# DLRM tower with CIN layers: renamed filter, semaphore and DRAM scratch objects, a dropped unused parameter, and a re-staggered start-up sequence on the vector engine

A Trainium2 kernel in raw Bass, reviewed for correctness before it was run.

## The reference

~~~python
import numpy as np
import jax
import jax.numpy as jnp
def _softmax(x, axis=-1):
    return jax.nn.softmax(x, axis=axis)
def _gelu(x):
    return jax.nn.gelu(x, approximate=True)
def _silu(x):
    return jax.nn.silu(x)
def _sigmoid(x):
    return jax.nn.sigmoid(x)
def _layernorm(x, axis=-1, eps=1e-05):
    m = jnp.mean(x, axis=axis, keepdims=True)
    v = jnp.var(x, axis=axis, keepdims=True)
    return (x - m) / jnp.sqrt(v + eps)
def _scatter_add(tgt, idx, src, axis=0):
    return tgt.at[idx].add(src)
def _segment_sum(src, seg, n):
    return jax.ops.segment_sum(src, seg, n)
kernel_name = 'mk_dlrm_tower_d1_rec_r8_c7aa76'
def setup_inputs(seed: int=0):
    np.random.seed(seed)
    _w = jnp.asarray
    def _rec_inputs():
        import jax
        import jax.numpy as jnp
        _tk = jax.random.key(seed)
        dense_ctx = jax.random.normal(jax.random.fold_in(_tk, 190), (1024, 16), jnp.float32)
        ids = jnp.stack([jax.random.randint(jax.random.fold_in(_tk, 200 + f), (1024,), 0, v, jnp.int32) for f, v in enumerate([1000, 125000, 125000, 12500, 1000, 125000, 125000, 1250, 125000, 1000, 125000, 125000, 1250, 1000, 12500, 1000, 1250, 12500, 1250, 1250, 1250, 12500, 1000, 1250, 1000, 1000, 1000, 12500, 1250, 1250, 1250, 12500])], axis=1)
        tbl_0 = 0.05 * jax.random.normal(jax.random.fold_in(_tk, 500 + 0), (1000, 32), jnp.float32)
        tbl_1 = 0.05 * jax.random.normal(jax.random.fold_in(_tk, 500 + 1), (125000, 32), jnp.float32)
        tbl_2 = 0.05 * jax.random.normal(jax.random.fold_in(_tk, 500 + 2), (125000, 32), jnp.float32)
        tbl_3 = 0.05 * jax.random.normal(jax.random.fold_in(_tk, 500 + 3), (12500, 32), jnp.float32)
        tbl_4 = 0.05 * jax.random.normal(jax.random.fold_in(_tk, 500 + 4), (1000, 32), jnp.float32)
        tbl_5 = 0.05 * jax.random.normal(jax.random.fold_in(_tk, 500 + 5), (125000, 32), jnp.float32)
        tbl_6 = 0.05 * jax.random.normal(jax.random.fold_in(_tk, 500 + 6), (125000, 32), jnp.float32)
        tbl_7 = 0.05 * jax.random.normal(jax.random.fold_in(_tk, 500 + 7), (1250, 32), jnp.float32)
        tbl_8 = 0.05 * jax.random.normal(jax.random.fold_in(_tk, 500 + 8), (125000, 32), jnp.float32)
        tbl_9 = 0.05 * jax.random.normal(jax.random.fold_in(_tk, 500 + 9), (1000, 32), jnp.float32)
        tbl_10 = 0.05 * jax.random.normal(jax.random.fold_in(_tk, 500 + 10), (125000, 32), jnp.float32)
        tbl_11 = 0.05 * jax.random.normal(jax.random.fold_in(_tk, 500 + 11), (125000, 32), jnp.float32)
        tbl_12 = 0.05 * jax.random.normal(jax.random.fold_in(_tk, 500 + 12), (1250, 32), jnp.float32)
        tbl_13 = 0.05 * jax.random.normal(jax.random.fold_in(_tk, 500 + 13), (1000, 32), jnp.float32)
        tbl_14 = 0.05 * jax.random.normal(jax.random.fold_in(_tk, 500 + 14), (12500, 32), jnp.float32)
        tbl_15 = 0.05 * jax.random.normal(jax.random.fold_in(_tk, 500 + 15), (1000, 32), jnp.float32)
        tbl_16 = 0.05 * jax.random.normal(jax.random.fold_in(_tk, 500 + 16), (1250, 32), jnp.float32)
        tbl_17 = 0.05 * jax.random.normal(jax.random.fold_in(_tk, 500 + 17), (12500, 32), jnp.float32)
        tbl_18 = 0.05 * jax.random.normal(jax.random.fold_in(_tk, 500 + 18), (1250, 32), jnp.float32)
        tbl_19 = 0.05 * jax.random.normal(jax.random.fold_in(_tk, 500 + 19), (1250, 32), jnp.float32)
        tbl_20 = 0.05 * jax.random.normal(jax.random.fold_in(_tk, 500 + 20), (1250, 32), jnp.float32)
        tbl_21 = 0.05 * jax.random.normal(jax.random.fold_in(_tk, 500 + 21), (12500, 32), jnp.float32)
        tbl_22 = 0.05 * jax.random.normal(jax.random.fold_in(_tk, 500 + 22), (1000, 32), jnp.float32)
        tbl_23 = 0.05 * jax.random.normal(jax.random.fold_in(_tk, 500 + 23), (1250, 32), jnp.float32)
        tbl_24 = 0.05 * jax.random.normal(jax.random.fold_in(_tk, 500 + 24), (1000, 32), jnp.float32)
        tbl_25 = 0.05 * jax.random.normal(jax.random.fold_in(_tk, 500 + 25), (1000, 32), jnp.float32)
        tbl_26 = 0.05 * jax.random.normal(jax.random.fold_in(_tk, 500 + 26), (1000, 32), jnp.float32)
        tbl_27 = 0.05 * jax.random.normal(jax.random.fold_in(_tk, 500 + 27), (12500, 32), jnp.float32)
        tbl_28 = 0.05 * jax.random.normal(jax.random.fold_in(_tk, 500 + 28), (1250, 32), jnp.float32)
        tbl_29 = 0.05 * jax.random.normal(jax.random.fold_in(_tk, 500 + 29), (1250, 32), jnp.float32)
        tbl_30 = 0.05 * jax.random.normal(jax.random.fold_in(_tk, 500 + 30), (1250, 32), jnp.float32)
        tbl_31 = 0.05 * jax.random.normal(jax.random.fold_in(_tk, 500 + 31), (12500, 32), jnp.float32)
        _rk = jax.random.fold_in(_tk, 7)
        W_top1 = 0.0606339 * jax.random.normal(jax.random.fold_in(_tk, 801), (272, 512), jnp.float32)
        W_top2 = 0.0441942 * jax.random.normal(jax.random.fold_in(_tk, 802), (512, 256), jnp.float32)
        W_top3 = 0.0625 * jax.random.normal(jax.random.fold_in(_tk, 803), (256, 1), jnp.float32)
        b_top1 = jnp.zeros((512,), jnp.float32)
        b_top2 = jnp.zeros((256,), jnp.float32)
        return (dense_ctx, ids, tbl_0, tbl_1, tbl_2, tbl_3, tbl_4, tbl_5, tbl_6, tbl_7, tbl_8, tbl_9, tbl_10, tbl_11, tbl_12, tbl_13, tbl_14, tbl_15, tbl_16, tbl_17, tbl_18, tbl_19, tbl_20, tbl_21, tbl_22, tbl_23, tbl_24, tbl_25, tbl_26, tbl_27, tbl_28, tbl_29, tbl_30, tbl_31, W_top1, b_top1, W_top2, b_top2, W_top3)
    dense_ctx, ids, tbl_0, tbl_1, tbl_2, tbl_3, tbl_4, tbl_5, tbl_6, tbl_7, tbl_8, tbl_9, tbl_10, tbl_11, tbl_12, tbl_13, tbl_14, tbl_15, tbl_16, tbl_17, tbl_18, tbl_19, tbl_20, tbl_21, tbl_22, tbl_23, tbl_24, tbl_25, tbl_26, tbl_27, tbl_28, tbl_29, tbl_30, tbl_31, W_top1, b_top1, W_top2, b_top2, W_top3 = _rec_inputs()
    def _L0_rec_setup():
        import jax, jax.numpy as jnp
        import numpy as np
        B, F, D = (512, 32, 32)
        LAYER_SIZE = [128, 128]
        def _cin_forward(inputs, filters):
            x0 = inputs
            prev = inputs
            outs = []
            for W in filters:
                z = jnp.einsum('bhd,bmd->bhmd', x0, prev)
                b, h, m, d = z.shape
                z = z.reshape(b, h * m, d)
                cur = jnp.einsum('bpd,pn->bnd', z, W[0])
                cur = jax.nn.relu(cur)
                prev = cur
                outs.append(cur)
            result = jnp.concatenate(outs, axis=1)
            return jnp.sum(result, axis=-1)
        key = jax.random.key(seed)
        k1, k2, k3 = jax.random.split(key, 3)
        inputs = jax.random.normal(k1, (B, F, D), dtype=jnp.float32)
        field_nums = [F] + LAYER_SIZE
        filter_0 = jax.random.normal(k2, (1, field_nums[0] * field_nums[0], field_nums[1]), dtype=jnp.float32) * 0.05
        filter_1 = jax.random.normal(k3, (1, field_nums[0] * field_nums[1], field_nums[2]), dtype=jnp.float32) * 0.05
        return {'inputs': inputs, 'filter_0': filter_0, 'filter_1': filter_1}
    _L0_rec_all = _L0_rec_setup()
    _L0_rec_in = {k: v for k, v in _L0_rec_all.items() if k in ('filter_0', 'filter_1')}
    del _L0_rec_all
    return {'dense_ctx': dense_ctx, 'ids': ids, 'tbl_0': tbl_0, 'tbl_1': tbl_1, 'tbl_2': tbl_2, 'tbl_3': tbl_3, 'tbl_4': tbl_4, 'tbl_5': tbl_5, 'tbl_6': tbl_6, 'tbl_7': tbl_7, 'tbl_8': tbl_8, 'tbl_9': tbl_9, 'tbl_10': tbl_10, 'tbl_11': tbl_11, 'tbl_12': tbl_12, 'tbl_13': tbl_13, 'tbl_14': tbl_14, 'tbl_15': tbl_15, 'tbl_16': tbl_16, 'tbl_17': tbl_17, 'tbl_18': tbl_18, 'tbl_19': tbl_19, 'tbl_20': tbl_20, 'tbl_21': tbl_21, 'tbl_22': tbl_22, 'tbl_23': tbl_23, 'tbl_24': tbl_24, 'tbl_25': tbl_25, 'tbl_26': tbl_26, 'tbl_27': tbl_27, 'tbl_28': tbl_28, 'tbl_29': tbl_29, 'tbl_30': tbl_30, 'tbl_31': tbl_31, 'W_top1': W_top1, 'b_top1': b_top1, 'W_top2': W_top2, 'b_top2': b_top2, 'W_top3': W_top3, 'L0_rec_filter_0': _L0_rec_in['filter_0'], 'L0_rec_filter_1': _L0_rec_in['filter_1']}
def reference(dense_ctx, ids, tbl_0, tbl_1, tbl_2, tbl_3, tbl_4, tbl_5, tbl_6, tbl_7, tbl_8, tbl_9, tbl_10, tbl_11, tbl_12, tbl_13, tbl_14, tbl_15, tbl_16, tbl_17, tbl_18, tbl_19, tbl_20, tbl_21, tbl_22, tbl_23, tbl_24, tbl_25, tbl_26, tbl_27, tbl_28, tbl_29, tbl_30, tbl_31, W_top1, b_top1, W_top2, b_top2, W_top3, L0_rec_filter_0, L0_rec_filter_1):
    import jax
    import jax.numpy as jnp
    def _L0_rec_ref(inputs, filter_0, filter_1):
        import jax, jax.numpy as jnp
        import numpy as np
        B, F, D = (512, 32, 32)
        LAYER_SIZE = [128, 128]
        def _cin_forward(inputs, filters):
            x0 = inputs
            prev = inputs
            outs = []
            for W in filters:
                z = jnp.einsum('bhd,bmd->bhmd', x0, prev)
                b, h, m, d = z.shape
                z = z.reshape(b, h * m, d)
                cur = jnp.einsum('bpd,pn->bnd', z, W[0])
                cur = jax.nn.relu(cur)
                prev = cur
                outs.append(cur)
            result = jnp.concatenate(outs, axis=1)
            return jnp.sum(result, axis=-1)
        return _cin_forward(inputs, (filter_0, filter_1))
    e = jnp.stack([tbl_0[ids[:, 0]], tbl_1[ids[:, 1]], tbl_2[ids[:, 2]], tbl_3[ids[:, 3]], tbl_4[ids[:, 4]], tbl_5[ids[:, 5]], tbl_6[ids[:, 6]], tbl_7[ids[:, 7]], tbl_8[ids[:, 8]], tbl_9[ids[:, 9]], tbl_10[ids[:, 10]], tbl_11[ids[:, 11]], tbl_12[ids[:, 12]], tbl_13[ids[:, 13]], tbl_14[ids[:, 14]], tbl_15[ids[:, 15]], tbl_16[ids[:, 16]], tbl_17[ids[:, 17]], tbl_18[ids[:, 18]], tbl_19[ids[:, 19]], tbl_20[ids[:, 20]], tbl_21[ids[:, 21]], tbl_22[ids[:, 22]], tbl_23[ids[:, 23]], tbl_24[ids[:, 24]], tbl_25[ids[:, 25]], tbl_26[ids[:, 26]], tbl_27[ids[:, 27]], tbl_28[ids[:, 28]], tbl_29[ids[:, 29]], tbl_30[ids[:, 30]], tbl_31[ids[:, 31]]], axis=1)
    z = _L0_rec_ref(e, L0_rec_filter_0, L0_rec_filter_1)
    z = z.reshape(z.shape[0], -1)
    h = jnp.concatenate([z, dense_ctx], axis=1)
    h = jnp.maximum(h @ W_top1 + b_top1, 0.0)
    h = jnp.maximum(h @ W_top2 + b_top2, 0.0)
    y = h @ W_top3
    return y
_drawn_inputs = setup_inputs
def setup_inputs(seed=0):
    import zlib
    import numpy as np
    out = dict(_drawn_inputs(seed))
    spreads = {'b_top1': (0.0, 0.436), 'b_top2': (0.0, 0.427)}
    factors = {'tbl_0': 5.937,
     'tbl_1': 5.811,
     'tbl_2': 5.743,
     'tbl_3': 6.152,
     'tbl_4': 6.409,
     'tbl_5': 5.885,
     'tbl_6': 5.998,
     'tbl_7': 6.093,
     'tbl_8': 6.172,
     'tbl_9': 5.997,
     'tbl_10': 5.981,
     'tbl_11': 6.311,
     'tbl_12': 5.972,
     'tbl_13': 5.941,
     'tbl_14': 6.063,
     'tbl_15': 5.857,
     'tbl_16': 6.273,
     'tbl_17': 6.343,
     'tbl_18': 6.203,
     'tbl_19': 6.534,
     'tbl_20': 5.996,
     'tbl_21': 6.063,
     'tbl_22': 5.993,
     'tbl_23': 6.246,
     'tbl_24': 6.012,
     'tbl_25': 5.949,
     'tbl_26': 5.854,
     'tbl_27': 6.259,
     'tbl_28': 6.161,
     'tbl_29': 6.179,
     'tbl_30': 6.196,
     'tbl_31': 5.768,
     'L0_rec_filter_1': 8.0}
    for name, (base, spread) in spreads.items():
        noise = np.random.default_rng([zlib.crc32(name.encode()), seed]).standard_normal(out[name].shape)
        drawn = base * np.exp(spread * noise) if base else spread * noise
        out[name] = jnp.asarray(drawn.astype(out[name].dtype))
    for name, factor in factors.items():
        out[name] = (out[name] * factor).astype(out[name].dtype)
    return out
~~~

## The kernel before

This version passed the check below.

Parts that the change does not touch are left out, as marked.

~~~python
import concourse.bass as bass
from concourse import mybir
from contextlib import ExitStack
BATCH, FIELDS, WIDTH, MAPS = 1024, 32, 32, 128
DENSE, HID1, HID2 = 16, 512, 256
P = 128
BATCH_TILES = BATCH // P
TILES = 4
GROUPS_OF_BT = WIDTH // TILES
GROUPS = BATCH_TILES * GROUPS_OF_BT
COLS = TILES * P
DIST = P // FIELDS
BLOCKS = 5
FULL = BLOCKS - 1
UNIT_H = COLS // MAPS
FILLS = FIELDS // UNIT_H
SLOTS = TILES * FILLS
FIRST_EARLY = 23
EARLY_FIELDS = GROUPS_OF_BT * TILES - FIRST_EARLY + 1
V_RING, S_RING = 2, 4
RING = V_RING + S_RING
OWNER = "XSVSSVSV"
DVE_UNITS = OWNER.count("V") * UNIT_H
ACT_BANKS = FILLS - OWNER.count("V")
FOLD_BANKS = OWNER.count("S")
FOLDS = TILES * 3 + 1
CONTRACT_AT = [8, 12, 19, 24, 25]
TURN_AT = 16
BLOCK_HIGH_AFTER = [30, 4, 12, 17]
FIELDS_AFTER, LAST_HIGH_AFTER, MAPS_AFTER = 6, 19, 25
EARLY_AFTER, TURNED_AFTER = 11, 17
PAIRS_AFTER = [29, 2, 10, 15, 18]
BLOCK_LOW_AFTER = [31, 5, 13, 18]
LAST_LOW_AFTER, SPLIT_AFTER, POOL_MAPS_AFTER = 21, 26, 2
LANES_AFTER, LANES_SUM_AFTER, TOTAL_AFTER, POOL_TOTAL_AFTER = 7, 13, 23, 23
HALF_FOLD_AFTER = [2, 5, 10, 15]
HALF_TURN_AT, HALF_COPY_AFTER = 21, 26
# ... lines 38 to 43 left out
def split_used(G, t):
    return G * BLOCKS + (t - 1 if t >= 2 else t + 2 - BLOCKS)
def positive(count):
    return not isinstance(count, int) or count > 0
def dlrm_tower(nc, dense, ids, tables, w_top1, b_top1, w_top2, b_top2, w_top3, filter0, filter1, out):
    fp32, fp32r, int32 = mybir.dt.float32, mybir.dt.float32r, mybir.dt.int32
    ALU, ACT, AX = mybir.AluOpType, mybir.ActivationFunctionType, mybir.AxisListType
    with ExitStack() as ctx:
        def sb(name, shape, dt=fp32):
            return ctx.enter_context(nc.sbuf_tensor(name, shape, dt))
        def pb(name, dt=fp32):
            return ctx.enter_context(nc.psum_tensor(name, [P, COLS], dt))
        def sem(name):
            return ctx.enter_context(nc.semaphore(name))
        identity = sb("identity", [P, P])
        field_match = sb("field_match", [P, FIELDS])
        split_high = sb("split_high", [P, FULL, MAPS], fp32r)
        split_low = sb("split_low", [P, FULL, MAPS], fp32r)
        last_filter = sb("last_filter", [P, MAPS], fp32r)
        takes_high = sb("takes_high", [P, 1])
        takes_low = sb("takes_low", [P, 1])
        filter1_full = sb("filter1_full", [P, FIELDS * MAPS])
        filter1_high = sb("filter1_high", [P, FIELDS * MAPS], fp32r)
        filter1_low = sb("filter1_low", [P, FIELDS * MAPS], fp32r)
        top1 = sb("top1", [P, 3, HID1])
        top2 = sb("top2", [P, HID1 // P, HID2])
        top3 = sb("top3", [P, HID2 // P])
        bias1 = sb("bias1", [P, HID1 // P])
        bias2 = sb("bias2", [P, HID2 // P])
        ids_all = sb("ids_all", [P, BATCH_TILES, FIELDS], int32)
        ids_now = sb("ids_now", [P, FIELDS], int32)
        gathered = sb("gathered", [P, FIELDS, WIDTH])
        embedded = sb("embedded", [P, FIELDS, BATCH_TILES * WIDTH])
# ... lines 77 to 112 left out
        y_row = pooled1[0:1, :]
        inner = [pb(f"inner{i}") for i in range(RING)]
        maps_sum = pb("maps_sum")
        turned = [pb("turned"), maps_sum]
        ids_loaded = sem("ids_loaded")
        filter0_loaded = sem("filter0_loaded")
        filter1_loaded = sem("filter1_loaded")
        top_loaded = sem("top_loaded")
        rows_gathered = sem("rows_gathered")
        embedded_ready = sem("embedded_ready")
        stored = sem("stored")
        identity_blank = sem("identity_blank")
        identity_ready = sem("identity_ready")
        match_ready = sem("match_ready")
        blanks_ready = sem("blanks_ready")
        pair_filter_ready = sem("pair_filter_ready")
        high_ready = sem("high_ready")
        low_ready = sem("low_ready")
        ids_ready = sem("ids_ready")
        fields_ready = sem("fields_ready")
        early_ready = sem("early_ready")
        fields_turned = sem("fields_turned")
        turned_copied = sem("turned_copied")
        turned_stored = sem("turned_stored")
        repeated_loaded = sem("repeated_loaded")
        moved_loaded = [sem(f"moved_loaded{t}") for t in range(BLOCKS)]
        pairs_ready = sem("pairs_ready")
        block_high_ready = sem("block_high_ready")
        block_low_ready = sem("block_low_ready")
        last_high_ready = sem("last_high_ready")
        last_low_ready = sem("last_low_ready")
# ... lines 144 to 163 left out
        def load_pairs(queue):
            def load(block_, first, count, row, apart):
                src = bass.AP(tensor=filter0.tensor, offset=row * MAPS,
                              ap=[[(FIELDS + 1) * MAPS, count], [apart * MAPS, 2], [1, MAPS]])
                queue.dma_start(pair_both[first:first + count, block_, :, :], src).then_inc(filter0_loaded, 16)
            half = FIELDS // 2
            diagonal = bass.AP(tensor=filter0.tensor, offset=0, ap=[[(FIELDS + 1) * MAPS, FIELDS], [1, MAPS]])
            queue.dma_start(pair_both[0:FIELDS, 0, 0, :], diagonal).then_inc(filter0_loaded, 16)
            for s in range(1, half):
                at = s % DIST * FIELDS
                load(s // DIST, at, FIELDS - s, s, (FIELDS - 1) * s)
                i = FIELDS - s
                load(s // DIST, at + i, s, (FIELDS + 1) * i + FIELDS * (s - FIELDS), (FIELDS - 1) * (FIELDS - s))
            for copy in range(4):
                load(FULL, copy * half, half, half, (FIELDS - 1) * half)
        PAIR_LOADS = 1 + 2 * (FIELDS // 2 - 1) + 4
        mlp_steps = [(half, layer, o) for layer, outs in ((1, HID1), (2, HID2)) for half in range(2)
                     for o in range(outs // P)]
        def steps_through(half, layer):
            return max(n + 1 for n, (h, l, _) in enumerate(mlp_steps) if (h, l) == (half, layer))
        spare = nc.dram_tensor("spare", (2, 2 * FIELDS, COLS), fp32, kind="Internal").ap()
        block = ctx.enter_context(nc.Block())
        @block.sync
        def _(sp):
            sp.dma_start(ids_all[:, :, :], ids.rearrange("(t p) f -> p t f", p=P)).then_inc(ids_loaded, 16)
            sp.dma_start(filter1_full[:, :].rearrange("m (h n) -> m h n", h=FIELDS),
                         filter1.rearrange("o (h m) n -> m (o h) n", m=MAPS)).then_inc(filter1_loaded, 16)
            sp.wait_ge(blanks_ready, 2)
            load_pairs(sp)
            sp.wait_ge(blanks_ready, 4)
            for k in range(2):
                sp.dma_start(top1[:, k, :], w_top1[k * P:(k + 1) * P, :]).then_inc(top_loaded, 16)
            sp.dma_start(top1[0:DENSE, 2, :], w_top1[2 * P:2 * P + DENSE, :]).then_inc(top_loaded, 16)
            sp.dma_start(top2[:, :, :], w_top2.rearrange("(k p) n -> p k n", p=P)).then_inc(top_loaded, 16)
            sp.dma_start(top3[:, :], w_top3.rearrange("(k p) n -> p (k n)", p=P),
                         allow_slow_non_contiguous=True).then_inc(top_loaded, 16)
            sp.dma_start(bias1[:, :], b_top1.rearrange("(k p) -> p k", p=P),
                         allow_slow_non_contiguous=True).then_inc(top_loaded, 16)
            sp.dma_start(bias2[:, :], b_top2.rearrange("(k p) -> p k", p=P),
                         allow_slow_non_contiguous=True).then_inc(top_loaded, 16)
            sp.dma_start(dense_in[:, :, 0:DENSE],
                         dense.rearrange("(t p) f -> p t f", p=P)).then_inc(top_loaded, 16)
            def spread_group(G, par):
                base = spare[par, 0, 0:1]
                def rows(first, step, count):
                    return bass.AP(tensor=base.tensor, offset=base.offset + first * COLS,
                                   ap=[[step * COLS, count], [COLS, FIELDS], [1, COLS]])
                def write(copy):
                    sp.dma_start(spare[par, copy * FIELDS:(copy + 1) * FIELDS, :].rearrange(
                        "f (j s) -> (f j) s", s=P), early_t[:, :]).then_inc(turned_stored, 16)
                def load_repeated():
                    sp.dma_start(repeated[:, :], rows(0, 0, DIST)).then_inc(repeated_loaded, 16)
                sp.wait_ge(turned_copied, G + 1)
                write(0)
                if positive(G):
                    sp.wait_ge(block_contracted, (G - 1) * BLOCKS + 1)
                write(1)
                sp.wait_ge(turned_stored, (G + 1) * 32)
                if not positive(G):
                    load_repeated()
                for t in range(FULL):
                    if t == FULL - 1 and positive(G):
                        sp.wait_ge(pairs_ready, G * BLOCKS)
                        load_repeated()
                    if t and positive(G):
                        sp.wait_ge(block_contracted, (G - 1) * BLOCKS + (t + 1))
                    sp.dma_start(pairs[:, t, :], rows(DIST * t, 1, DIST)).then_inc(moved_loaded[t], 16)
                if positive(G):
                    sp.wait_ge(last_low_ready, G)
                sp.dma_start(pairs[0:2 * FIELDS, FULL, :], rows(DIST * FULL, 0, 2)).then_inc(moved_loaded[FULL], 16)
            def batch_tile(bt, more):
                for g in range(GROUPS_OF_BT):
                    spread_group(bt * GROUPS_OF_BT + g, g % 2)
            batch_tile(0, True)
            with sp.Fori(1, BATCH_TILES) as bt:
                sp.wait_ge(rows_gathered, (bt + 1) * (16 * FIELDS))
                sp.dma_start(embedded[:, :, bass.ds(bt * WIDTH, WIDTH)],
                             gathered[:, :, :]).then_inc(embedded_ready, 16)
                batch_tile(bt, True)
            sp.wait_ge(y_ready, 2)
            sp.dma_start(out.rearrange("b o -> o b"), y_row[0:1, :]).then_inc(stored, 16)
            sp.wait_ge(stored, 16)
        @block.gpsimd
        def _(pool):
            nc.gpsimd.memset(identity[:, :], 1.0).then_inc(identity_blank, 1)
            pool.wait_ge(identity_blank, 1)
            nc.gpsimd.affine_select(out=identity[:, :], in_=identity[:, :], compare_op=ALU.is_equal,
                                    fill=0.0, base=0, pattern=[[-1, P]],
                                    channel_multiplier=1).then_inc(identity_ready, 1)
            def next_ids(bt):
                if positive(bt):
                    pool.wait_ge(ids_ready, bt)
                nc.gpsimd.tensor_copy(ids_now[:, :], ids_all[:, bass.ds(bt, 1), :].rearrange(
                    "p t f -> p (t f)")).then_inc(ids_ready, 1)
                pool.wait_ge(ids_ready, bt + 1)
            def gather(f, landing):
                pool.indirect_dma_start(landing[:, f, 0:WIDTH], None, tables[f][:, :],
                                        bass.IndirectOffsetOnAxis(ap=ids_now[:, f:f + 1], axis=0)
                                        ).then_inc(rows_gathered, 16)
            def fold_tile(group, j):
# ... lines 264 to 267 left out
                nc.gpsimd.tensor_tensor(fold1[:, :], scaled[:, j % 2, 0:1024], scaled[:, j % 2, 1024:2048],
                                        ALU.add).then_inc(folded, 1)
                pool.wait_ge(folded, before + 1)
                nc.gpsimd.tensor_tensor(fold2[:, :], fold1[:, 0:512], fold1[:, 512:1024],
                                        ALU.add).then_inc(folded, 1)
                pool.wait_ge(folded, before + 2)
                nc.gpsimd.tensor_tensor(fold3[:, j, :], fold2[:, 0:256], fold2[:, 256:512],
                                        ALU.add).then_inc(folded, 1)
                if j == TILES - 1:
                    pool.wait_ge(folded, before + 3)
                    if positive(group):
                        pool.wait_ge(total_ready, group)
                    nc.gpsimd.tensor_tensor(fold4[:, :].rearrange("p (j n) -> p j n", j=TILES),
                                            fold3[:, :, 0:MAPS], fold3[:, :, MAPS:2 * MAPS],
                                            ALU.add).then_inc(folded, 1)
            def batch_tile(bt, more1, more2):
                for n in range(GROUPS_OF_BT * TILES):
                    if more2 and n == FIRST_EARLY:
                        pool.wait_ge(rows_gathered, (bt + 2) * (16 * FIELDS))
                        pool.wait_ge(embedded_ready, (bt + 1) * 16)
                        next_ids(bt + 2)
                    fold_tile(bt * GROUPS_OF_BT + n // TILES, n % TILES)
# ... lines 290 to 297 left out
            for f in range(FIELDS):
                gather(f, embedded)
            pool.wait_ge(rows_gathered, 16 * FIELDS)
            next_ids(1)
            for f in range(EARLY_FIELDS):
                gather(f, gathered)
            batch_tile(0, True, True)
            with pool.Fori(1, BATCH_TILES - 2) as bt:
                batch_tile(bt, True, True)
            batch_tile(BATCH_TILES - 2, True, False)
            batch_tile(BATCH_TILES - 1, False, False)
        @block.scalar
        def _(act):
            act.wait_ge(filter1_loaded, 16)
            nc.scalar.activation(filter1_high[:, :], filter1_full[:, :], ACT.Copy).then_inc(high_ready, 1)
            act.wait_ge(pair_filter_ready, 1)
            nc.scalar.activation(split_high[:, :, :], pair_sum[:, 0:FULL, :], ACT.Copy).then_inc(high_ready, 1)
            nc.scalar.activation(last_high.bitcast(fp32r), pair_sum[:, FULL, :], ACT.Copy).then_inc(high_ready, 1)
            def rows_of(G):
                return embedded[:, :, bass.ds(G * TILES, TILES)].rearrange("p f j -> p j f")
            def fields_can_be_taken(G):
                if positive(G // GROUPS_OF_BT):
                    act.wait_ge(embedded_ready, G // GROUPS_OF_BT * 16)
                if positive(G - 1):
                    act.wait_ge(unit_added, (G - 1) * (TILES * DVE_UNITS))
                    act.wait_ge(bank_scaled, (G - 1) * (TILES * ACT_BANKS))
            def take_fields(G, par):
                nc.scalar.activation(fields[:, par, :, :], rows_of(G), ACT.Copy).then_inc(fields_ready, 1)
            def early_can_be_taken(G):
                if positive(G // GROUPS_OF_BT):
                    act.wait_ge(embedded_ready, G // GROUPS_OF_BT * 16)
                if positive(G):
                    act.wait_ge(fields_turned, G)
            def take_early(G):
                nc.scalar.activation(early[:, :, :], embedded[:, :, bass.ds(G * TILES, TILES)],
                                     ACT.Copy).then_inc(early_ready, 1)
            def take_block_high(G, t):
                act.wait_ge(pairs_ready, G * BLOCKS + (t + 1))
                if positive(split_used(G, t)):
                    act.wait_ge(block_contracted, split_used(G, t))
                nc.scalar.activation(block_high[:, t % 2, :], pairs[:, t, :],
                                     ACT.Copy).then_inc(block_high_ready, 1)
            def take_last_high(G):
                act.wait_ge(pairs_ready, (G + 1) * BLOCKS)
                if positive(G):
                    act.wait_ge(block_contracted, G * BLOCKS)
                nc.scalar.activation(last_pairs[0:2 * FIELDS, :], pairs[0:2 * FIELDS, FULL, :],
                                     ACT.Copy).then_inc(last_high_ready, 1)
            def take_turned(G):
                act.wait_ge(fields_turned, G + 1)
                if positive(G):
                    act.wait_ge(turned_stored, G * 32)
                nc.scalar.activation(early_t[:, :], turned[0][:, 0:P], ACT.Copy).then_inc(turned_copied, 1)
            def take_maps(G, par):
                act.wait_ge(block_contracted, (G + 1) * BLOCKS)
                if positive(G - 1):
                    act.wait_ge(inner_ready, (G - 1) * SLOTS)
                nc.scalar.activation(maps_high[:, par, :], maps_sum[:, :],
                                     ACT.Relu).then_inc(maps_high_ready, 1)
            def group(G, par, more1, more2):
                for k in range(SLOTS):
                    j, b = k // FILLS, k % FILLS
                    if OWNER[b] == "V":
                        continue
                    if b == 0 and positive(G * TILES + (j - 1)):
                        act.wait_ge(folded, G * FOLDS + ((j - 2) * 3 + 1 if j >= 2 else (j + 2) * 3 + 1 - FOLDS))
                        act.wait_ge(unit_added, G * (TILES * DVE_UNITS) + ((j - 2) * DVE_UNITS + UNIT_H))
                    if more1 and k == FIELDS_AFTER:
                        fields_can_be_taken(G + 1)
                    if more2 and k == EARLY_AFTER:
                        early_can_be_taken(G + 2)
                    act.wait_ge(inner_ready, G * SLOTS + (k + 1))
                    for c in range(UNIT_H):
                        h = b * UNIT_H + c
# ... lines 372 to 376 left out
                        last = nc.scalar.activation(dst, inner[bank_of(k)][:, c * MAPS:(c + 1) * MAPS],
                                                    ACT.Copy, scale=fields[:, par, j, h:h + 1])
                    last.then_inc(bank_scaled, 1)
                    if more1 and k == FIELDS_AFTER:
                        take_fields(G + 1, 1 - par)
# ... lines 382 to 391 left out
                    if more2 and k == TURNED_AFTER:
                        take_turned(G + 2)
            act.wait_ge(rows_gathered, 16 * FIELDS)
            take_early(0)
            take_fields(0, 0)
# ... lines 397 to 411 left out
            group(GROUPS - 1, 1, False, False)
            act.wait_ge(top_loaded, 16 * 8)
            for n, (half, layer, o) in enumerate(mlp_steps):
                act.wait_ge(hidden_summed, n + 1)
                dst, bias = (hidden1, bias1) if layer == 1 else (hidden2, bias2)
                nc.scalar.activation(dst[:, o, half * 512:(half + 1) * 512], inner[n % RING][:, :],
                                     ACT.Relu, bias=bias[:, o:o + 1]).then_inc(hidden_ready, 1)
            for half in range(2):
                act.wait_ge(y_summed, half + 1)
                nc.scalar.activation(y_row[0:1, half * 512:(half + 1) * 512], turned[half][0:1, :],
                                     ACT.Copy).then_inc(y_ready, 1)
        @block.vector
        def _(dve):
            nc.vector.memset(pair_both[:, 0, 1, :], 0.0).then_inc(blanks_ready, 1)
            nc.vector.memset(pair_both[:, FULL, :, :], 0.0).then_inc(blanks_ready, 1)
            dve.wait_ge(identity_ready, 1)
            nc.vector.tensor_reduce(field_match[:, :], identity[:, :].rearrange("p (q f) -> p f q", f=FIELDS),
                                    AX.X, ALU.add).then_inc(match_ready, 1)
            dve.wait_ge(match_ready, 1)
            nc.vector.tensor_reduce(takes_high[:, :], field_match[:, 0:FIELDS // 2], AX.X,
                                    ALU.add).then_inc(last_filter_steps, 1)
            nc.vector.tensor_reduce(takes_low[:, :], field_match[:, FIELDS // 2:FIELDS], AX.X,
                                    ALU.add).then_inc(last_filter_steps, 1)
            nc.vector.memset(dense_in[:, :, :], 0.0).then_inc(blanks_ready, 1)
            nc.vector.memset(top1[:, 2, :], 0.0).then_inc(blanks_ready, 1)
            nc.vector.memset(last_pairs[2 * FIELDS:P, :].bitcast(fp32), 0.0).then_inc(last_filter_steps, 1)
            nc.vector.memset(pooled0_wide[:, :], 0.0).then_inc(pooled0_added, 1)
            dve.wait_ge(high_ready, 1)
            nc.vector.tensor_tensor(filter1_low[:, :], filter1_full[:, :],
                                    filter1_high[:, :].bitcast(fp32), ALU.subtract).then_inc(low_ready, 1)
            dve.wait_ge(low_ready, 1)
            nc.vector.memset(pooled1_wide[:, :], 0.0).then_inc(pooled1_added, 1)
            dve.wait_ge(filter0_loaded, 16 * PAIR_LOADS)
            nc.vector.tensor_tensor(pair_sum[:, :, :], pair_both[:, :, 0, :], pair_both[:, :, 1, :],
                                    ALU.add).then_inc(pair_filter_ready, 1)
            dve.wait_ge(pair_filter_ready, 1)
            dve.wait_ge(high_ready, 2)
            nc.vector.tensor_tensor(split_low[:, :, :], pair_sum[:, 0:FULL, :],
                                    split_high[:, :, :].bitcast(fp32), ALU.subtract).then_inc(low_ready, 1)
            dve.wait_ge(high_ready, 3)
            nc.vector.tensor_tensor(last_low[:, :], pair_sum[:, FULL, :], last_high,
                                    ALU.subtract).then_inc(last_filter_steps, 1)
            dve.wait_ge(last_filter_steps, 4)
            nc.vector.tensor_scalar(last_low[:, :], last_low[:, :], takes_low[:, 0:1], None,
                                    ALU.mult).then_inc(last_filter_steps, 1)
            dve.wait_ge(last_filter_steps, 5)
            nc.vector.scalar_tensor_tensor(out=last_filter[:, :], in0=last_high,
                                           scalar=takes_high[:, 0:1], in1=last_low[:, :],
                                           op0=ALU.mult, op1=ALU.add).then_inc(last_filter_steps, 1)
            def make_pairs(G, t):
                rows = slice(0, P if t < FULL else 2 * FIELDS)
                dve.wait_ge(repeated_loaded, (G + 1) * 16)
                dve.wait_ge(moved_loaded[t], (G + 1) * 16)
                nc.vector.tensor_tensor(pairs[rows, t, :], pairs[rows, t, :], repeated[rows, :],
                                        ALU.mult).then_inc(pairs_ready, 1)
            def take_block_low(G, t):
                dve.wait_ge(block_high_ready, G * FULL + (t + 1))
                if positive(split_used(G, t)):
                    dve.wait_ge(block_contracted, split_used(G, t))
                at = t % 2
                nc.vector.tensor_tensor(block_low[:, at, :], pairs[:, t, :], block_high[:, at, :].bitcast(fp32),
                                        ALU.subtract).then_inc(block_low_ready, 1)
            def take_last_low(G):
                dve.wait_ge(last_high_ready, G + 1)
                rows = slice(FIELDS, 2 * FIELDS)
                nc.vector.tensor_tensor(last_pairs[rows, :], pairs[rows, FULL, :],
                                        last_pairs[rows, :].bitcast(fp32), ALU.subtract).then_inc(last_low_ready, 1)
            def split_maps(G, par):
                dve.wait_ge(maps_high_ready, G + 1)
                nc.vector.scalar_tensor_tensor(out=maps_low[:, par, :], in0=maps_sum[:, :], scalar=0.0,
                                               in1=maps_high[:, par, :].bitcast(fp32), op0=ALU.max,
                                               op1=ALU.subtract).then_inc(maps_low_ready, 1)
            def pool_maps(G):
                dve.wait_ge(maps_high_ready, G + 1)
                dve.wait_ge(pooled0_added, G + 1)
                acc = pooled0_wide[:, bass.ds(G // GROUPS_OF_BT * COLS, COLS)]
                nc.vector.scalar_tensor_tensor(out=acc, in0=maps_sum[:, :], scalar=0.0, in1=acc,
                                               op0=ALU.max, op1=ALU.add).then_inc(pooled0_added, 1)
            def halve_lanes(G, par):
                dve.wait_ge(pooled1_added, G + 1)
                dve.wait_ge(unit_added, (G + 1) * (TILES * DVE_UNITS))
                nc.vector.tensor_tensor(lanes_half[:, :].rearrange("p (a n) -> p a n", a=2),
                                        lanes[:, par, 0:2, :], lanes[:, par, 2:4, :],
                                        ALU.add).then_inc(lanes_halved, 1)
            def sum_lanes(G):
                dve.wait_ge(lanes_halved, G + 1)
                nc.vector.tensor_tensor(lanes_sum[:, :], lanes_half[:, 0:COLS], lanes_half[:, COLS:2 * COLS],
                                        ALU.add).then_inc(lanes_summed, 1)
            def sum_total(G):
                dve.wait_ge(lanes_summed, G + 1)
                dve.wait_ge(folded, (G + 1) * FOLDS)
                nc.vector.tensor_tensor(total[:, :], lanes_sum[:, :], fold4[:, :],
                                        ALU.add).then_inc(total_ready, 1)
            def pool_total(G):
                dve.wait_ge(total_ready, G + 1)
                dve.wait_ge(pooled1_added, G + 1)
                acc = pooled1_wide[:, bass.ds(G // GROUPS_OF_BT * COLS, COLS)]
                nc.vector.scalar_tensor_tensor(out=acc, in0=total[:, :], scalar=0.0, in1=acc,
                                               op0=ALU.max, op1=ALU.add).then_inc(pooled1_added, 1)
            def fold_pooled(wide, narrow, first, end):
                v = wide[:, first * COLS:end * COLS].rearrange("p (t j n) -> p t n j", j=TILES, n=P)
                nc.vector.tensor_reduce(narrow[:, first * P:end * P].rearrange("p (t n) -> p t n", n=P), v,
                                        AX.X, ALU.add).then_inc(pooled_folded, 1)
            def copy_turned(half):
                for src, dst in ((0, pooled1_t), (1, dense_t)):
                    dve.wait_ge(top_turned, half * 2 + src + 1)
                    nc.vector.tensor_copy(dst[:, half * 512:(half + 1) * 512],
                                          turned[src][:, :]).then_inc(top_turned_copied, 1)
            def group(G, par, more1, more2):
                for k in range(SLOTS):
                    j, b = k // FILLS, k % FILLS
# ... lines 523 to 530 left out
                    for c in range(UNIT_H):
# ... lines 532 to 537 left out
                        nc.vector.scalar_tensor_tensor(out=acc, in0=inner[bank_of(k)][:, c * MAPS:(c + 1) * MAPS],
                                                       scalar=fields[:, par, j, h:h + 1], in1=before,
                                                       op0=ALU.mult, op1=ALU.add).then_inc(unit_added, 1)
                    if not more1 and k in HALF_FOLD_AFTER:
                        n = HALF_FOLD_AFTER.index(k)
# ... lines 543 to 555 left out
                        pool_total(G - 1)
                    if k == POOL_MAPS_AFTER:
                        pool_maps(G)
                    if more1 and k in PAIRS_AFTER[1:]:
                        make_pairs(G + 1, PAIRS_AFTER.index(k))
                    if more2 and k == BLOCK_LOW_AFTER[0]:
                        take_block_low(G + 2, 0)
                    if more1 and k in BLOCK_LOW_AFTER[1:]:
                        take_block_low(G + 1, BLOCK_LOW_AFTER.index(k))
                    if more1 and k == LAST_LOW_AFTER:
                        take_last_low(G + 1)
                    if more1 and k == SPLIT_AFTER:
                        split_maps(G + 1, 1 - par)
                    if more2 and k == PAIRS_AFTER[0]:
                        make_pairs(G + 2, 0)
            for t in range(BLOCKS):
                make_pairs(0, t)
                if t < FULL:
                    take_block_low(0, t)
            take_last_low(0)
            split_maps(0, 0)
            make_pairs(1, 0)
            take_block_low(1, 0)
            group(0, 0, True, True)
            group(1, 1, True, True)
            with dve.Fori(1, GROUPS // 2 - 1) as pair:
                group(pair * 2, 0, True, True)
                group(pair * 2 + 1, 1, True, True)
            half_tiles = BATCH_TILES // 2
            group(GROUPS - 2, 0, True, False)
            group(GROUPS - 1, 1, False, False)
            halve_lanes(GROUPS - 1, 1)
            dve.wait_ge(pooled0_added, GROUPS + 1)
            fold_pooled(pooled0_wide, pooled0, half_tiles, BATCH_TILES)
# ... lines 590 to 595 left out
            copy_turned(1)
        @block.tensor
        def _(pe):
            def turn_fields(G):
                pe.wait_ge(early_ready, G + 1)
                if positive(G):
                    pe.wait_ge(turned_copied, G)
                nc.tensor.transpose(turned[0][:, 0:P], early[:, :, :].rearrange("p f j -> p (f j)"),
                                    identity[:, :]).then_inc(fields_turned, 1)
            def contract(G, t):
                if t == 0 and positive(G):
                    pe.wait_ge(maps_low_ready, G)
                    pe.wait_ge(pooled0_added, G + 1)
                pe.wait_ge(block_low_ready, G * FULL + (t + 1))
                high, low = block_high[:, t % 2, :], block_low[:, t % 2, :]
                nc.tensor.matmul(maps_sum[:, :], split_high[:, t, :], low, start=(t == 0), stop=False)
                nc.tensor.matmul(maps_sum[:, :], split_low[:, t, :], high, start=False, stop=False)
                last = nc.tensor.matmul(maps_sum[:, :], split_high[:, t, :], high, start=False, stop=False)
                last.then_inc(block_contracted, 1)
            def contract_last(G):
                pe.wait_ge(last_low_ready, G + 1)
                nc.tensor.matmul(maps_sum[:, :], last_filter[:, :], last_pairs[:, :], start=False,
                                 stop=True).then_inc(block_contracted, 1)
            def turn_half(half):
                pe.wait_ge(pooled_folded, 4 + 3 * half)
                if half == 0:
                    pe.wait_ge(top_loaded, 16 * 8)
                    pe.wait_ge(pooled0_added, GROUPS + 1)
                else:
                    pe.wait_ge(top_turned_copied, 2)
                for src in range(2):
                    for j in range(TILES):
                        bt = half * TILES + j
                        a = pooled1[:, bt * P:(bt + 1) * P] if src == 0 else dense_in[:, bt, :]
                        last = nc.tensor.transpose(turned[src][:, j * P:(j + 1) * P], a, identity[:, :])
                    last.then_inc(top_turned, 1)
            def group(G, par, more1, more2):
                pe.wait_ge(maps_low_ready, G + 1)
                for k in range(SLOTS):
# ... lines 635 to 657 left out
                    nc.tensor.matmul(y[:, :], high, filter1_high[:, cols], start=False,
                                     stop=True).then_inc(inner_ready, 1)
            pe.wait_ge(identity_ready, 1)
            turn_fields(0)
            turn_fields(1)
            pe.wait_ge(low_ready, 2)
            for t in range(FULL):
                contract(0, t)
# ... lines 666 to 676 left out
            for n, (half, layer, o) in enumerate(mlp_steps):
# ... lines 678 to 689 left out
                for k, (w, x) in enumerate(terms):
                    last = nc.tensor.matmul(inner[n % RING][:, :], w, x, start=(k == 0),
                                            stop=(k == len(terms) - 1))
                last.then_inc(hidden_summed, 1)
            for half in range(2):
                pe.wait_ge(hidden_ready, steps_through(half, 2))
                for k in range(HID2 // P):
                    last = nc.tensor.matmul(turned[half][0:1, :], top3[:, k:k + 1],
                                            hidden2[:, k, half * 512:(half + 1) * 512],
                                            start=(k == 0), stop=(k == HID2 // P - 1))
                last.then_inc(y_summed, 1)
_INS = (["dense_ctx", "ids"] + [f"tbl_{f}" for f in range(FIELDS)]
        + ["W_top1", "b_top1", "W_top2", "b_top2", "W_top3", "L0_rec_filter_0", "L0_rec_filter_1"])
def kernel(**inputs):
# ... lines 704 to 709 left out
    for name in _INS:
        a = _np.ascontiguousarray(inputs[name])
        arrays[f"in_{name}"] = a
        ap[name] = nc.dram_tensor(f"in_{name}", a.shape, _mybir.dt.from_np(a.dtype), kind="ExternalInput").ap()
    out = nc.dram_tensor("out_y", (BATCH, 1), _mybir.dt.float32, kind="ExternalOutput").ap()
# ... lines 715 to 720 left out
~~~

## The change

The change tidies names: the split layer-0 filter becomes `filter0_high` and `filter0_low`, its semaphore becomes `pair_sum_ready`, and the DRAM scratch becomes `wrapped_fields`. The sync queue's `batch_tile` loses a parameter it never used. For group 0, the vector engine now forms the pair products one block ahead of the low-part subtraction. The product for block t+1 can then run while the scalar engine rounds block t to its high part.

~~~diff
--- before.py
+++ after.py
@@ -56,10 +56,10 @@
         def sem(name):
             return ctx.enter_context(nc.semaphore(name))
         identity = sb("identity", [P, P])
         field_match = sb("field_match", [P, FIELDS])
-        split_high = sb("split_high", [P, FULL, MAPS], fp32r)
-        split_low = sb("split_low", [P, FULL, MAPS], fp32r)
+        filter0_high = sb("filter0_high", [P, FULL, MAPS], fp32r)
+        filter0_low = sb("filter0_low", [P, FULL, MAPS], fp32r)
         last_filter = sb("last_filter", [P, MAPS], fp32r)
         takes_high = sb("takes_high", [P, 1])
         takes_low = sb("takes_low", [P, 1])
         filter1_full = sb("filter1_full", [P, FIELDS * MAPS])
@@ -124,9 +124,9 @@
         identity_blank = sem("identity_blank")
         identity_ready = sem("identity_ready")
         match_ready = sem("match_ready")
         blanks_ready = sem("blanks_ready")
-        pair_filter_ready = sem("pair_filter_ready")
+        pair_sum_ready = sem("pair_sum_ready")
         high_ready = sem("high_ready")
         low_ready = sem("low_ready")
         ids_ready = sem("ids_ready")
         fields_ready = sem("fields_ready")
@@ -180,9 +180,9 @@
         mlp_steps = [(half, layer, o) for layer, outs in ((1, HID1), (2, HID2)) for half in range(2)
                      for o in range(outs // P)]
         def steps_through(half, layer):
             return max(n + 1 for n, (h, l, _) in enumerate(mlp_steps) if (h, l) == (half, layer))
-        spare = nc.dram_tensor("spare", (2, 2 * FIELDS, COLS), fp32, kind="Internal").ap()
+        wrapped_fields = nc.dram_tensor("wrapped_fields", (2, 2 * FIELDS, COLS), fp32, kind="Internal").ap()
         block = ctx.enter_context(nc.Block())
         @block.sync
         def _(sp):
             sp.dma_start(ids_all[:, :, :], ids.rearrange("(t p) f -> p t f", p=P)).then_inc(ids_loaded, 16)
@@ -203,14 +203,14 @@
                          allow_slow_non_contiguous=True).then_inc(top_loaded, 16)
             sp.dma_start(dense_in[:, :, 0:DENSE],
                          dense.rearrange("(t p) f -> p t f", p=P)).then_inc(top_loaded, 16)
             def spread_group(G, par):
-                base = spare[par, 0, 0:1]
+                base = wrapped_fields[par, 0, 0:1]
                 def rows(first, step, count):
                     return bass.AP(tensor=base.tensor, offset=base.offset + first * COLS,
                                    ap=[[step * COLS, count], [COLS, FIELDS], [1, COLS]])
                 def write(copy):
-                    sp.dma_start(spare[par, copy * FIELDS:(copy + 1) * FIELDS, :].rearrange(
+                    sp.dma_start(wrapped_fields[par, copy * FIELDS:(copy + 1) * FIELDS, :].rearrange(
                         "f (j s) -> (f j) s", s=P), early_t[:, :]).then_inc(turned_stored, 16)
                 def load_repeated():
                     sp.dma_start(repeated[:, :], rows(0, 0, DIST)).then_inc(repeated_loaded, 16)
                 sp.wait_ge(turned_copied, G + 1)
@@ -230,17 +230,17 @@
                     sp.dma_start(pairs[:, t, :], rows(DIST * t, 1, DIST)).then_inc(moved_loaded[t], 16)
                 if positive(G):
                     sp.wait_ge(last_low_ready, G)
                 sp.dma_start(pairs[0:2 * FIELDS, FULL, :], rows(DIST * FULL, 0, 2)).then_inc(moved_loaded[FULL], 16)
-            def batch_tile(bt, more):
+            def batch_tile(bt):
                 for g in range(GROUPS_OF_BT):
                     spread_group(bt * GROUPS_OF_BT + g, g % 2)
-            batch_tile(0, True)
+            batch_tile(0)
             with sp.Fori(1, BATCH_TILES) as bt:
                 sp.wait_ge(rows_gathered, (bt + 1) * (16 * FIELDS))
                 sp.dma_start(embedded[:, :, bass.ds(bt * WIDTH, WIDTH)],
                              gathered[:, :, :]).then_inc(embedded_ready, 16)
-                batch_tile(bt, True)
+                batch_tile(bt)
             sp.wait_ge(y_ready, 2)
             sp.dma_start(out.rearrange("b o -> o b"), y_row[0:1, :]).then_inc(stored, 16)
             sp.wait_ge(stored, 16)
         @block.gpsimd
@@ -309,10 +309,10 @@
         @block.scalar
         def _(act):
             act.wait_ge(filter1_loaded, 16)
             nc.scalar.activation(filter1_high[:, :], filter1_full[:, :], ACT.Copy).then_inc(high_ready, 1)
-            act.wait_ge(pair_filter_ready, 1)
-            nc.scalar.activation(split_high[:, :, :], pair_sum[:, 0:FULL, :], ACT.Copy).then_inc(high_ready, 1)
+            act.wait_ge(pair_sum_ready, 1)
+            nc.scalar.activation(filter0_high[:, :, :], pair_sum[:, 0:FULL, :], ACT.Copy).then_inc(high_ready, 1)
             nc.scalar.activation(last_high.bitcast(fp32r), pair_sum[:, FULL, :], ACT.Copy).then_inc(high_ready, 1)
             def rows_of(G):
                 return embedded[:, :, bass.ds(G * TILES, TILES)].rearrange("p f j -> p j f")
             def fields_can_be_taken(G):
@@ -442,13 +442,13 @@
             dve.wait_ge(low_ready, 1)
             nc.vector.memset(pooled1_wide[:, :], 0.0).then_inc(pooled1_added, 1)
             dve.wait_ge(filter0_loaded, 16 * PAIR_LOADS)
             nc.vector.tensor_tensor(pair_sum[:, :, :], pair_both[:, :, 0, :], pair_both[:, :, 1, :],
-                                    ALU.add).then_inc(pair_filter_ready, 1)
-            dve.wait_ge(pair_filter_ready, 1)
+                                    ALU.add).then_inc(pair_sum_ready, 1)
+            dve.wait_ge(pair_sum_ready, 1)
             dve.wait_ge(high_ready, 2)
-            nc.vector.tensor_tensor(split_low[:, :, :], pair_sum[:, 0:FULL, :],
-                                    split_high[:, :, :].bitcast(fp32), ALU.subtract).then_inc(low_ready, 1)
+            nc.vector.tensor_tensor(filter0_low[:, :, :], pair_sum[:, 0:FULL, :],
+                                    filter0_high[:, :, :].bitcast(fp32), ALU.subtract).then_inc(low_ready, 1)
             dve.wait_ge(high_ready, 3)
             nc.vector.tensor_tensor(last_low[:, :], pair_sum[:, FULL, :], last_high,
                                     ALU.subtract).then_inc(last_filter_steps, 1)
             dve.wait_ge(last_filter_steps, 4)
@@ -567,12 +567,12 @@
                     if more1 and k == SPLIT_AFTER:
                         split_maps(G + 1, 1 - par)
                     if more2 and k == PAIRS_AFTER[0]:
                         make_pairs(G + 2, 0)
-            for t in range(BLOCKS):
-                make_pairs(0, t)
-                if t < FULL:
-                    take_block_low(0, t)
+            make_pairs(0, 0)
+            for t in range(FULL):
+                make_pairs(0, t + 1)
+                take_block_low(0, t)
             take_last_low(0)
             split_maps(0, 0)
             make_pairs(1, 0)
             take_block_low(1, 0)
@@ -607,11 +607,11 @@
                     pe.wait_ge(maps_low_ready, G)
                     pe.wait_ge(pooled0_added, G + 1)
                 pe.wait_ge(block_low_ready, G * FULL + (t + 1))
                 high, low = block_high[:, t % 2, :], block_low[:, t % 2, :]
-                nc.tensor.matmul(maps_sum[:, :], split_high[:, t, :], low, start=(t == 0), stop=False)
-                nc.tensor.matmul(maps_sum[:, :], split_low[:, t, :], high, start=False, stop=False)
-                last = nc.tensor.matmul(maps_sum[:, :], split_high[:, t, :], high, start=False, stop=False)
+                nc.tensor.matmul(maps_sum[:, :], filter0_high[:, t, :], low, start=(t == 0), stop=False)
+                nc.tensor.matmul(maps_sum[:, :], filter0_low[:, t, :], high, start=False, stop=False)
+                last = nc.tensor.matmul(maps_sum[:, :], filter0_high[:, t, :], high, start=False, stop=False)
                 last.then_inc(block_contracted, 1)
             def contract_last(G):
                 pe.wait_ge(last_low_ready, G + 1)
                 nc.tensor.matmul(maps_sum[:, :], last_filter[:, :], last_pairs[:, :], start=False,
~~~

## The check

The check is the build for the chip, then a run in the instruction-level simulator with its race detector on. The run must end, and the outputs must be finite and agree with the reference within bounds. The ways it can end:

A. it passes
B. a data race: two accesses to the same memory (SBUF, PSUM or DRAM) that nothing orders, a PSUM bank conflict among them
C. a semaphore race: a wait that different increments can meet, or an increment or clear that is not ordered with a wait and can change what the wait sees
D. deadlock or hang: instructions wait on each other for ever, whether the build finds the cycle, the simulator stops, or the run times out
E. NaN or inf turns up in an output or on the way
F. wrong values: finite, but they differ from the reference by more than the check allows
G. a read of memory that was never written or still holds another tile's data, or an access out of bounds
H. the build refuses the kernel: no space, an operand or instruction that the hardware rules do not allow, or a check of the builder such as low-precision accumulation
I. the chip stops the program with an error

## The review, before the run

The only change to the instruction stream is the vector prologue. The old order was mp0, bl0, mp1, bl1, mp2, bl2, mp3, bl3, mp4, where mp is `make_pairs(0, t)` and bl is `take_block_low(0, t)`. The new order is mp0, mp1, bl0, mp2, bl1, mp3, bl2, mp4, bl3. The counts stay at five `pairs_ready` and four `block_low_ready` increments, so every later threshold keeps its meaning.

**Deadlock.** Each mp(t+1) now comes before bl(t), so it must not depend on bl(t).
- mp waits on `repeated_loaded` ≥ 16 and `moved_loaded[t]` ≥ 16.
- For G=0 the sync queue passes `turned_copied` ≥ 1 and `turned_stored` ≥ 32, then issues `load_repeated()` and all five pair loads. Each wait on `block_contracted`, `pairs_ready` or `last_low_ready` is behind `positive(G)`, and `positive(0)` is false. In particular `moved_loaded[4]` does not need bl3.
- bl2 waits for `block_contracted` ≥ 1, since `split_used(0,2)` = 1. `contract(0,0)` needs `block_low_ready` ≥ 1, and bl0 is earlier in the stream.
- bl3 waits for 2, which needs bl1, also earlier. bl0 and bl1 have negative thresholds and skip the wait.
- On the scalar engine, block_high 2 needs `pairs_ready` ≥ 3 and one contraction. mp2 and bl0 both precede bl2, so no cycle forms.

**`pairs`.** mp(t+1) writes block t+1 in place, while bl(t) reads block t, so the two are disjoint.
- bl(t) reads what mp(t) wrote on the same engine. The order is explicit: `dve.wait_ge(block_high_ready, G * FULL + (t + 1))`, and the scalar engine first waits `pairs_ready, G * BLOCKS + (t + 1)`.
- Group 1 reloads block t only after `block_contracted` ≥ t+1. That count implies bl(t) is done. Block 0 is covered by the wait before `write(1)`.
- The tail block is reloaded after `last_low_ready` ≥ 1.

**`repeated`.** This place deserves the least trust, because `pairs_ready` = 5 can now arrive before bl3. Group 1's `load_repeated()` waits for exactly that count. Only `make_pairs` reads `repeated`, and mp4 is the last of the five for group 0. bl3 reads `pairs[:, 3, :]` and `block_high`. The reload of block 3 waits separately for `block_contracted` ≥ 4, so the early count releases nothing that bl3 still needs.

**`block_high`, `block_low`.** Slot 0 is rewritten for t=2 after `contract(0,0)`, and slot 1 for t=3 after `contract(0,1)`. For G=1, t=0, `split_used` gives 2, although slot 0 was last used by contraction 3. On the vector engine, `split_maps(0, 0)` comes first and waits for `maps_high_ready`. The scalar engine raises that only after all five contractions. Neither this order nor the scalar stream has changed.

**`last_pairs`.** `take_last_high(0)` still waits for `pairs_ready` ≥ 5, and `take_last_low(0)` waits for `last_high_ready` ≥ 1. Neither relied on bl3.

**Semaphores.** `pairs_ready` may now run one ahead of the scalar engine's wait. One in-order engine makes every increment, and the waits are ≥. The steady state already does this: at k=18 `make_pairs(G + 1, 4)` is issued before `take_block_low(G + 1, 3)`. Each block keeps its own `moved_loaded[t]`, so concurrent loads cannot fill each other's count.

**PSUM.** The three matmuls per block, their start and stop flags and the waits on `maps_sum` are the same. Only the operand names differ.

**Renames and build.** The visible uses of `split_high`, `split_low`, `pair_filter_ready` and `spare` are all replaced, and `split_used` is a different, untouched name. Both sync calls of `batch_tile` match the new signature. The Pool engine's function of that name is separate. A stale name in an elided line would stop the build. The elided parts look like buffer views and call sequences, so that risk is small.

**Shapes, dtypes, numerics.** Tile shapes, fp32r types and the arithmetic per block are unchanged. Every block is loaded before its product, so no read is uninitialised.

Chances: A 95%, B 1.5%, C 0.5%, D 1%, E 0.2%, F 0.5%, G 0.3%, H 0.9%, I 0.1%.

Forecast: A.

## The result

The version passed the check.

## Why

The version before passed and the version after passed. Apart from names and an unused parameter, the printed change alters only the order of nine calls at the start of the vector stream. It holds because the counts stay the same, and no wait or reload relied on the old neighbourhood of a product and a subtraction.

**No cycle.** The new order is mp0, mp1, bl0, mp2, bl1, mp3, bl2, mp4, bl3, where mp is `make_pairs(0, t)` and bl is `take_block_low(0, t)`. For group 0, mp waits only on its two loads. In `spread_group`, the waits on `block_contracted`, `pairs_ready` and `last_low_ready` all sit behind `positive(G)`, false for 0, so the five loads do not depend on any bl. bl2 waits for one contraction, which needs bl0. bl3 waits for two, which needs bl1. Both are earlier in the stream.

With the products still in order, a bl placed before its own mp would hang. It waits for `block_high_ready`, which the scalar engine raises only after the `pairs_ready` of the later mp (not run).

**`pairs` inside group 0.** mp(t+1) writes block t+1 while bl(t) reads block t. bl(t) sees the finished product through `dve.wait_ge(block_high_ready, G * FULL + (t + 1))`, behind the scalar engine's `act.wait_ge(pairs_ready, G * BLOCKS + (t + 1))`.

**The count of five.** Before, `pairs_ready` = 5 came after bl3 in the in-order vector stream. Now it can come before. Group 1 uses that count for `load_repeated()`, and in the printed lines `repeated` is read only by `make_pairs`, whose fifth call for group 0 is mp4.

Block 3 of `pairs` has its own guard, `sp.wait_ge(block_contracted, (G - 1) * BLOCKS + (t + 1))`, which asks for 4. The fourth contraction needs bl3's increment of `block_low_ready`. Had block 3 been guarded by `pairs_ready` alone, the old order would have kept bl3 safe and the new one would let the reload race with it (not run).

**Split buffers across groups.** `split_used(1, 0)` is 2, but slot 0 was last read by the third contraction. The start-up order closes this:
- `split_maps(0, 0)` waits for `maps_high_ready`, raised after five contractions.
- `make_pairs(1, 0)` follows it on the vector engine, so `pairs_ready` = 6 implies all five.
- `take_block_high(1, 0)` waits for that 6, and `take_block_low(1, 0)` comes later still.

Moving `make_pairs(1, 0)` ahead of `split_maps(0, 0)` would drop this chain, but `block_high` would keep another: `make_pairs(1, 0)` waits for group 1's `load_repeated()`, which the sync queue issues after its wait for three contractions at t=2 (not run).

**Counts.** Five products and four subtractions remain. If the leading `make_pairs(0, 0)` were lost, only four increments would come before `take_last_low(0)`, while `take_last_high(0)` asks for five (not run).

**Not settled.** Neither run shows which waits are necessary, nor whether the stagger saves time. The scalar engine's start-up calls after `take_fields(0, 0)` are in lines left out, so their order is inferred from the waits and the pass.

## On a chip

The pass leaves open whether the rounding of a `Copy` into fp32r on the chip matches the simulator closely enough for the high and low parts; nothing shown settles this. The Trainium skill's page on VectorE perf modes warns that a same-engine read-after-write with no semaphore can read stale data; here the code puts one between mp(t) and bl(t), through the scalar engine. No time on a chip is shown, so the gain from the stagger is open too.

## The review in hindsight

The forecast was right. The deciding step was to ask what the earlier arrival of `pairs_ready` = 5 releases: "The reload of block 3 waits separately for `block_contracted` ≥ 4, so the early count releases nothing that bl3 still needs." Every count of `pairs_ready` from 2 to 5 now arrives one subtraction earlier; for this one the review named the wait that guards block 3.

One argument was thinner than it needed to be. For the threshold of 2 at G=1, t=0, the vector engine's wait in `split_maps(0, 0)` directly covers only `block_low`. For `block_high` the review leaned on the scalar stream being unchanged, although most of its start-up is in omitted lines. The printed code gives a full chain: `take_block_high(1, 0)` waits for `pairs_ready` ≥ 6, raised by `make_pairs(1, 0)` after `split_maps(0, 0)`.

## What to carry to other kernels

When calls on one in-order engine are reordered, list every count that now arrives earlier than some neighbour, and check each waiter on it for data that the delayed call still reads or writes. A guard that looks one short, as `split_used` does here, can be covered by another wait further up the chain, so find that chain and check that the reordering leaves it whole. For a stagger, check that each call still comes after everything its own waits need.
